# A change to a kernel

A Trainium2 kernel in raw Bass. Each change is traced through the code before it is run; then its result is given, and at the end why.

## The inputs

The reference program's inputs, by name, type and shape:

~~~text
L0_attn_x: float32 [2, 1024, 256]
L0_attn_norm_w: float32 [256]
L0_attn_norm_b: float32 [256]
L0_attn_x_proj_w: float32 [256, 256]
L0_attn_dt_proj_w: float32 [256, 128]
L0_attn_dt_proj_b: float32 [256]
L0_attn_A_log: float32 [256, 64]
L0_attn_D_param: float32 [256]
L0_attn_out_proj_w: float32 [256, 256]
L0_ffn_gate_w: float32 [64, 256]
L0_ffn_gate_bias: float32 [64]
L0_ffn_w_up_shared: float32 [256, 512]
L0_ffn_w_down_shared: float32 [512, 256]
L0_ffn_w1_experts: float32 [64, 256, 128]
L0_ffn_w2_experts: float32 [64, 128, 256]
~~~

## The kernel

This version passes the check below. Parts that the changes do not touch are left out, as marked.

~~~python
import numpy as np
import concourse.bass as bass
from concourse import mybir
from contextlib import ExitStack
P = 128
T = 2048
NBATCH = 2
L = T // NBATCH
D = 256
N = 64
RANK = 128
PERIOD = 64
EXPERTS, TOPK, GROUPS, TOPG = 64, 6, 8, 4
INTER, SHARED = 128, 512
SCALE = 2.5
EPS = 1e-5
BIG = 1e30
TT = T // P
BLK = 8
CH = D // BLK
PAIRS = CH // 2
SL = NBATCH * PAIRS
GRP = 8
PRE = 1
NPRE = PRE * SL
LATE = (BLK - 1) * SL + 8
COMB = 9
MPI = 15
MBUF = 3
NPAIR = MPI * (BLK - 1 - PRE)
NMT = 2 * NPAIR
NXT = NMT + 4
DLEAD, GLEAD, ULEAD = 2, 4, 3
SUB = 4
NPK = 4
NGS = 6
GSLEAD = 8
YSTEP = (0, 3, 6, 8, 10, 12, 14, 16, 16)
assert LATE == (BLK - 1) * SL + GSLEAD and NMT >= (T * TOPK + EXPERTS * (P - 1)) // P
PARTS = 3
ROWS = PARTS * 2 * SUB
RING = 12
def state_space_and_experts(nc, x, xprojT, dtT, vecs, A_l, outT, gateT, gbias, w_up, w_down, w_exp, out):
    f32, bf16 = mybir.dt.float32, mybir.dt.bfloat16
    i32, u32 = mybir.dt.int32, mybir.dt.uint32
    ALU, ACT, AX = mybir.AluOpType, mybir.ActivationFunctionType, mybir.AxisListType
    ctx = ExitStack()
    with ctx:
        def sb(name, shape, dt=f32):
            return ctx.enter_context(nc.sbuf_tensor(name, shape, dt))
        def sem(name):
            return ctx.enter_context(nc.semaphore(name))
        parts_d = nc.dram_tensor("parts_d", (2, PARTS, D, T), bf16, kind="Internal").ap()
        xg_d = nc.dram_tensor("xg_d", (NXT * P, D), f32, kind="Internal").ap()
        xs_d = nc.dram_tensor("xs_d", (T, D), f32, kind="Internal").ap()
        yg_d = nc.dram_tensor("yg_d", (NMT * P, D), f32, kind="Internal").ap()
        g_d = nc.dram_tensor("g_d", (D, NBATCH, L), f32, kind="Internal").ap()
        ys_d = nc.dram_tensor("ys_d", (D, NBATCH, L), f32, kind="Internal").ap()
        map_d = nc.dram_tensor("map_d", (2 * P, 1), u32, kind="Internal").ap()
        X = sb("X", [P, TT, D])
        XN = sb("XN", [P, TT, D])
# ... lines 62 to 65 left out
        emap = sb("emap", [1, 2 * P], u32)
# ... lines 67 to 69 left out
        B2 = sb("B2", [P, T])
        CB = sb("CB", [P, NBATCH, PERIOD, 32])
        H = sb("H", [P, 2 * GRP, L])
        U = sb("U", [P, 4, L])
        GS = sb("GS", [P, 2, L])
        PK = sb("PK", [P, NPK, 512], bf16)
        sel = sb("sel", [P, SUB, P], bf16)
        YS = sb("YS", [P, 2, P])
        XG = sb("XG", [P, MBUF, 2, D])
        WE = sb("WE", [P, MBUF, 2, 2 * INTER + D])
        W1 = WE[:, :, :, 0:2 * INTER].rearrange("p a u (k i) -> p a u k i", k=2)
        W2 = WE[:, :, :, 2 * INTER:]
        XT = sb("XT", [P, 2, 2, P])
        RL = sb("RL", [P, 2, P])
        AS = sb("AS", [P, 2, P])
        YO = sb("YO", [P, MBUF, 2, D])
        ps = ctx.enter_context(nc.psum_tensor("ps", [P, 8, 512], f32))
# ... lines 87 to 97 left out
        prt = H[:, 15, :].bitcast(bf16).rearrange("p (a t) -> p a t", a=2)
        XN2 = H[:, 8:12, :].rearrange("p a (b c) -> p (a b) c", c=D)
        prt3 = GS[:, :, :].rearrange("p a t -> p (a t)").bitcast(bf16).rearrange("p (a t) -> p a t", a=4)
        gslot = [X[:, 4 * n:4 * n + 4, :].rearrange("p a d -> p (a d)") for n in range(4)] + [GS[:, 0, :], GS[:, 1, :]]
        wup = WE[:, 0, :, :]
        wdn = WE[:, 1, :, :].rearrange("p u (k m) -> p (u k) m", k=2)
        hid = [WE[:, 2, 0, :], WE[:, 2, 1, :], XG[:, 0, :, :].rearrange("p u d -> p (u d)"),
# ... lines 105 to 111 left out
        OH = [H[:, 8 + k // 2, k % 2 * 512:(k % 2 + 1) * 512].bitcast(bf16) for k in range(TOPK)]
# ... lines 113 to 137 left out
        zeros_stored = sem("zeros_stored")
# ... lines 139 to 170 left out
        dt_bcast = sem("dt_bcast")
        g_bcast = sem("g_bcast")
        a_ready = sem("a_ready")
        g_used = sem("g_used")
        u_pool = sem("u_pool")
# ... lines 176 to 194 left out
        s_pk = [sem(f"parts_loaded{n}") for n in range(NPK)]
        s_gs = [sem(f"g_rows_loaded{n}") for n in range(NGS)]
        g_stored = sem("g_stored")
        sel_ready = sem("sel_ready")
        s_ys = [sem(f"y_stored{b}") for b in range(2)]
        s_mx = [sem(f"moe_loaded{b}") for b in range(MBUF)]
        s_mo = [sem(f"moe_stored{b}") for b in range(MBUF)]
# ... lines 202 to 204 left out
        def row(n):
            return WE[:, n % RING // 4, n % 4 // 2, n % 2 * D:(n % 2 + 1) * D]
        def at_least_0(value):
            return max(value, 0) if isinstance(value, int) else value
        def vector_tile(i):
            return i < NPRE or i >= LATE or i % 4 == 3
        def on_gpsimd(it, c):
            return not vector_tile(it * SL + c) if isinstance(it, int) else c % 4 != 3
        def by_gpsimd(it, c):
            if isinstance(it, int):
                return sum(not vector_tile(i) for i in range(it * SL + c))
            return (it - PRE) * (SL // 4 * 3) + c // 4 * 3 + min(c % 4, 3)
        def by_vector(it, c):
            if isinstance(it, int):
                return sum(vector_tile(i) for i in range(it * SL + c))
            return NPRE + (it - PRE) * (SL // 4) + c // 4
        def gs_slot(it, c):
            return by_gpsimd(it if isinstance(it, int) else PRE, c) % NGS
        def two_g(it, c):
            return isinstance(it, int) and (it * SL + c < NPRE or it * SL + c >= LATE)
        def half_g(it, c):
            return not two_g(it, c) and not on_gpsimd(it, c)
        def a_tile(c):
            return ps[:, 2 * (c % 2):2 * (c % 2) + 2, :].rearrange("p a c -> p (a c)")
        def beyond(it, c):
            return isinstance(it, int) and it * SL + c >= BLK * SL
        block = ctx.enter_context(nc.Block())
        JOBS = ([("xnT", q, "act") for q in range(8)] + [("logit", q, "act") for q in range(2)]
# ... lines 233 to 235 left out
        JN = {(k, q): n for n, (k, q, _) in enumerate(JOBS)}
        def job_bank(n):
            return n % 8 if n < 32 else 2 + (n - 32) % 6
        assert JN["dpre", 3] == 25 and JN["dt", 0] == 32
        SH_CUT = (14, 28, 2 * TT)
        STORED = [0, 6, 12, 18]
        def evac_no(n):
            return sum(1 for _, _, c in JOBS[:n + 1] if c == JOBS[n][2])
        @block.sync
        def _(sp):
# ... lines 246 to 258 left out
            for c in range(0, NXT, 8):
                n = min(8, NXT - c)
                sp.dma_start(zr[:, c:c + n, :], CB[:, :, :, :].rearrange("p b r m -> p (b r m)")[:, 0:n * D].rearrange("p (a d) -> p a d", d=D))\
                    .then_inc(zeros_stored, 16)
            sp.wait_ge(map_ready, 1)
            for c in range(2):
                sp.dma_start(map_d[c * P:(c + 1) * P, :],
                             mapv[:, c:c + 1]).then_inc(map_stored, 16)
            sp.wait_ge(map_stored, 32)
            sp.dma_start(emap[:, :], map_d.rearrange("a b -> b a")).then_inc(map_loaded, 16)
            sp.wait_ge(map_loaded, 16)
            def load_rates(block_no, b):
                sp.dma_start(Acur[:, b, :], Aneg[:, bass.ds(block_no * PAIRS, PAIRS)]).then_inc(s_acur[b], 16)
            def load_sub(block_no, q):
                b, ch = q // (PAIRS // SUB), q % (PAIRS // SUB) * 2 * SUB
                for g in range(4):
                    t0 = b * L + 512 * (g % 2)
                    sp.dma_start(PK[32 * g:32 * g + ROWS, q % NPK, :],
                                 parts_d[g // 2, :, bass.ds(block_no * CH + ch, 2 * SUB), t0:t0 + 512])\
                        .then_inc(s_pk[q % NPK], 16)
            def load_g(block_no, c, slot_no):
                b, pair = c // PAIRS % NBATCH, c % PAIRS
                for d2 in (1, 0):
                    sp.dma_start(gslot[slot_no][d2 * N:(d2 + 1) * N, :],
                                 g_d[bass.ds(block_no * CH + 2 * pair + d2, 1), b, :].broadcast_to((N, L)))\
                        .then_inc(s_gs[slot_no], 16)
            for q in range(4):
                h, b = q // 2, q % 2
                if q == 3:
# ... lines 288 to 295 left out
                for kind in range(2):
                    sp.wait_ge(split_ready, 2 * q + kind + 1)
                    for a in range(PARTS):
                        src = (prt[:, kind, :] if a == 2 else prt3[:, 2 * kind + a, :])
                        sp.dma_start(parts_d[kind, a, h * P:(h + 1) * P, b * L:(b + 1) * L], src)\
                            .then_inc(parts_stored, 16)
                    if kind == 1:
                        sp.dma_start(g_d[h * P:(h + 1) * P, b, :], dtg[:, 1, :]).then_inc(g_stored, 16)
            sp.wait_ge(parts_stored, 16 * 24)
            sp.wait_ge(g_stored, 16 * 4)
            sp.wait_ge(xs_stored, 16)
            def load_expert(m, par):
                sp.dma_start(XG[:, par, :, :],
                             xg_d[bass.ds(m * 2 * P, 2 * P), :].rearrange("(u p) d -> p u d", p=P))\
                    .then_inc(s_mx[par], 16)
                for u in range(2):
                    e = sp.value_load(emap[0:1, bass.ds(m * 2 + u, 1)], min_val=0, max_val=EXPERTS - 1)
                    sp.dma_start(WE[:, par, u, :],
                                 w_exp[bass.ds(e, 1)].rearrange("e p n -> (e p) n")).then_inc(s_mx[par], 16)
            def store_group(F, blk, s):
                par = s // GRP % 2
                sp.wait_ge(y_evac, F + 1)
                b, half = (s // PAIRS), (s // GRP) % 2
                for d2 in range(2):
                    dst = ys_d.rearrange("(k w g q) b (r c) -> k w b q r g c", k=BLK, w=2, q=2, r=PERIOD)
                    dst = dst[bass.ds(blk, 1), half, b, d2].rearrange("k r g c -> (k r) g c")
                    src = YS[d2:P - 1 + d2:2, par, :].rearrange("r (g c) -> r g c", g=GRP)
                    sp.dma_start(dst, src).then_inc(s_ys[par], 16)
            def body(it, moe):
                for s in range(SL):
                    if s % PAIRS == 0:
                        if not beyond(it, s + PAIRS):
                            sp.wait_ge(scan_done, it * SL + s)
                            load_rates(it + s // PAIRS, 1 - s // PAIRS)
                    if s % SUB == 0:
                        q = s // SUB + NPK - 1
                        if not beyond(it, q * SUB):
                            sp.wait_ge(dt_bcast, at_least_0(it * SL + (q - NPK + 1) * SUB))
                            load_sub(it + q // (SL // SUB), q % (SL // SUB))
                    c = s + GSLEAD
                    if not beyond(it, c) and on_gpsimd(it, c):
                        n = by_gpsimd(it, c)
                        sp.wait_ge(xs_stored, 16)
                        if not isinstance(n, int) or n >= NGS:
                            sp.wait_ge(u_pool, n - (NGS - 3))
                        load_g(it + c // SL, c % SL, gs_slot(it, c))
                    if s % GRP == GRP - 1:
                        F = it * 4 + s // GRP - 1
                        if not (isinstance(F, int) and F < 0):
                            ps_, pblk = ((s - GRP), it) if s >= GRP else (s - GRP + SL, it - 1)
                            store_group(F, pblk, ps_)
                    if moe:
                        j = (s - 1) // 2
                        if s % 2 == 1 and j < MPI:
                            m = (it - PRE) * MPI + j
                            sp.wait_ge(moe_L2, m + 1)
                            load_expert(m + 2, (j + 2) % MBUF)
                        j = s // 2 - 2 if s % 2 == 0 else MPI - 1 if s == SL - 1 else -1
                        if j >= 0:
                            m = (it - PRE) * MPI + j
                            sp.wait_ge(moe_out, m + 3)
                            sp.dma_start(yg_d[bass.ds(m * 2 * P, 2 * P), :].rearrange("(u p) d -> p u d", p=P),
                                         YO[:, j % MBUF, :, :]).then_inc(s_mo[j % MBUF], 16)
            for it in range(PRE):
                body(it, False)
            sp.wait_ge(scattered, 16 * TT * TOPK)
            for m in range(MBUF - 1):
                load_expert(m, m)
            with sp.Fori(PRE, BLK - 1) as it:
                body(it, True)
            sp.dma_start(XN[:, :, :], xs_d.rearrange("(k p) d -> p k d", p=P)).then_inc(x_again, 16)
            sp.wait_ge(u_pool, by_gpsimd(BLK, 0) + 2)
            sp.dma_start(wo, outT).then_inc(wend_in, 16)
            body(BLK - 1, False)
            sp.wait_ge(y_filled, BLK * 4 - 1)
            for par in range(2):
                sp.wait_ge(s_ys[par], 32 * ((BLK * 4 - par) // 2))
            sp.dma_start(H[:, 4:6, :], ys_d[0:P, :, :]).then_inc(s_yT, 16)
            store_group(BLK * 4 - 1, BLK - 1, SL - GRP)
            for par in range(2):
                sp.wait_ge(s_ys[par], 32 * (BLK * 4 // 2))
            sp.wait_ge(s_yT, 16)
            sp.dma_start(H[:, 6:8, :], ys_d[P:2 * P, :, :]).then_inc(s_yT, 16)
# ... lines 379 to 381 left out
            for par in range(2):
                sp.wait_ge(s_os[par], 16 * TT // 2)
            for par in range(MBUF):
                sp.wait_ge(s_mo[par], 16 * (NPAIR // MBUF + 1))
                sp.wait_ge(s_mx[par], 48 * len(range(par, NPAIR + MBUF - 1, MBUF)))
        @block.gpsimd
        def _(pool):
            nc.gpsimd.memset(CB[:, :, :, :], 0.0).then_inc(zero_set, 1)
            nc.gpsimd.memset(ident[:, :], 0.0).then_inc(pchain, 1)
            nc.gpsimd.memset(sel[:, :, :], 0.0).then_inc(pchain, 1)
            pool.wait_ge(pchain, 1)
            nc.gpsimd.affine_select(out=ident[:, :], in_=ident[:, :], compare_op=ALU.not_equal, fill=1.0,
                                    base=0, pattern=[[-1, P]], channel_multiplier=1).then_inc(consts, 1)
            nc.gpsimd.memset(tri, 1.0).then_inc(pchain, 1)
            nc.gpsimd.memset(ltri, 1.0).then_inc(pchain, 1)
            nc.gpsimd.memset(onesb, 1.0).then_inc(consts, 1)
            nc.gpsimd.memset(U[:, 0, 0:1], 0.0).then_inc(u_pool, 2)
            nc.gpsimd.memset(U[:, 0, 1:2], 0.0).then_inc(moe_L2, 1)
            nc.gpsimd.memset(U[:, 0, 2:3], 0.0).then_inc(moe_out, 2)
            for par in range(MBUF):
                nc.gpsimd.memset(U[:, 0, 3 + par:4 + par], 0.0).then_inc(s_mo[par], 16)
            nc.gpsimd.iota(iota_e, pattern=[[1, EXPERTS]], base=0, channel_multiplier=0,
                           allow_small_or_imprecise_dtypes=True).then_inc(consts, 1)
# ... lines 405 to 411 left out
            nc.gpsimd.affine_select(out=ltri, in_=ltri, compare_op=ALU.is_gt, fill=0.0, base=0,
                                    pattern=[[1, P]], channel_multiplier=-1).then_inc(consts, 1)
            pool.wait_ge(consts, 6)
            for a in range(PARTS):
                for g in range(4):
                    pool.wait_ge(sel_ready, 4 * a + g)
                    v = sel[32 * g:32 * g + 32, :, :].rearrange("p j (h n) -> p j h n", h=2)
                    nc.gpsimd.affine_select(out=v, in_=v, compare_op=ALU.not_equal, fill=1.0, base=-2 * SUB * a,
                                            pattern=[[-2, SUB], [-1, 2], [0, N]], channel_multiplier=1)\
                        .then_inc(sel_ready, 1)
            pool.wait_ge(sel_ready, 4 * PARTS)
            def scatter(k, t):
                pool.indirect_dma_start(xg_d, bass.IndirectOffsetOnAxis(ap=slot[:, k, t:t + 1].bitcast(u32), axis=0),
                                        XN[:, t, :], None).then_inc(scattered, 16)
            def body(it):
                for s in range(SL):
                    c = s + GLEAD
                    if not beyond(it, c) and on_gpsimd(it, c):
                        pool.wait_ge(s_gs[gs_slot(it, c)], (by_gpsimd(it, c) - gs_slot(it, c)) * 32 // NGS + 32)
                        pool.wait_ge(scan_done, it * SL + c - 3)
                        b = c // PAIRS % NBATCH
                        nc.gpsimd.tensor_tensor(U[:, c % 4, :], gslot[gs_slot(it, c)], B2[:, b * L:(b + 1) * L],
                                                ALU.mult).then_inc(u_pool, 1)
            def add_shared(first, last):
                for t in range(first, last):
                    pool.wait_ge(sh_copied, t + 1)
                    nc.gpsimd.tensor_tensor(X[:, t, :], shared_out[t % 2], X[:, t, :], ALU.add).then_inc(sh_ready, 1)
            add_shared(0, TT - 4)
            pool.wait_ge(slots_ready, 1)
            pool.wait_ge(zeros_stored, 16 * ((NXT + 7) // 8))
            for k in range(TOPK):
                for t in range(TT):
                    scatter(k, t)
# ... lines 445 to 450 left out
            body(BLK - 1)
            for par in range(MBUF):
                pool.wait_ge(s_mo[par], 16 * (NPAIR // MBUF + 1))
            pool.wait_ge(s_mx[(NPAIR + 1) % MBUF], 48 * ((NPAIR + 1) // MBUF + 1))
            pool.wait_ge(s_mx[NPAIR % MBUF], 48 * (NPAIR // MBUF + 1))
            for t in range(TT):
                for k in range(TOPK):
                    n = t * TOPK + k
                    pool.wait_ge(comb, at_least_0(n - RING + 1))
                    pool.indirect_dma_start(row(n), None, yg_d,
                                            bass.IndirectOffsetOnAxis(ap=slot[:, k, t:t + 1].bitcast(u32), axis=0))\
                        .then_inc(s_g[n % RING], 16)
        @block.scalar
        def _(act):
            for ln in range(2):
                act.wait_ge(stats_ready, ln + 1)
                nc.scalar.activation(rstd[:, :], rtmp[:, 0, :], ACT.Sqrt).then_inc(sqrt_ready, 1)
            for q in range(8):
                act.wait_ge(job_done, JN["xnT", q] + 1)
                h, g4 = q % 2, q // 2
                nc.scalar.copy(xnT[:, h, 512 * g4:512 * g4 + 512], ps[:, job_bank(JN["xnT", q]), :])\
                    .then_inc(act_evac, 1)
            for q in range(2):
                n = JN["logit", q]
                act.wait_ge(job_done, n + 1)
                nc.scalar.activation(U[:, 2, q * 512:(q + 1) * 512], ps[:, job_bank(n), :], ACT.Exp, scale=-1.0)\
                    .then_inc(act_evac, 1)
# ... lines 478 to 512 left out
            def decay(it, c):
                b, pair = c // PAIRS % NBATCH, c % PAIRS
                if pair == 0:
                    act.wait_ge(s_acur[b], (it + c // SL + 1) * 16)
                act.wait_ge(dt_bcast, it * SL + c + 1)
                nc.scalar.activation(a_tile(c), a_tile(c), ACT.Exp, scale=Acur[:, b, pair:pair + 1]).then_inc(a_ready, 1)
            def evac_group(F, par):
                if isinstance(F, int) and F < 0:
                    return
                act.wait_ge(y_filled, F + 1)
                act.wait_ge(s_ys[par], at_least_0((F - par) * 16))
                nc.scalar.copy(YS[:, par, :], ps[:, 7, 0:P]).then_inc(y_evac, 1)
            def body(it, moe):
                for s in range(SL):
                    if not beyond(it, s + DLEAD):
                        decay(it, s + DLEAD)
                    j = s // 2
                    m = (it - PRE) * MPI + j
                    if moe and s % 2 == 0 and 1 <= j <= MPI:
                        act.wait_ge(moe_L1, m)
                        nc.scalar.activation(RL[:, :, :], ps[:, 4, 0:2 * P].rearrange("p (u t) -> p u t", u=2), ACT.Relu)\
                            .then_inc(moe_relu, 1)
                        act.wait_ge(moe_relu, m)
                        act.wait_ge(moe_L2, m)
                        nc.scalar.activation(AS[:, :, :], RL[:, :, :], ACT.Square).then_inc(moe_sq, 1)
                    if moe and s % 2 == 0 and j < MPI:
                        act.wait_ge(moe_T, m + 1)
                        nc.scalar.copy(XT[:, :, :, :].rearrange("p u k t -> p (u k t)"), ps[:, 6, :]).then_inc(moe_xT, 1)
                    if moe and s % 2 == 1 and 1 <= j <= MPI:
                        act.wait_ge(moe_L2, m + 1)
                        act.wait_ge(s_mo[(j - 1) % MBUF], (it - PRE) * (16 * MPI // MBUF) + (j - 1) // MBUF * 16 + 16)
                        nc.scalar.copy(YO[:, (j - 1) % MBUF, :, :].rearrange("p u d -> p (u d)"), ps[:, 6, :])\
                            .then_inc(moe_out, 1)
                    if s % GRP == GRP - 1:
                        evac_group(it * 4 + s // GRP - 1, (s // GRP - 1) % 2)
            for c in range(DLEAD):
                decay(0, c)
# ... lines 550 to 556 left out
        def _(dve):
            count = [0]
            def link(ins):
                count[0] += 1
                ins.then_inc(chain, 1)
                dve.wait_ge(chain, count[0])
            V = nc.vector
            def layernorm(src, dst, ln):
                for k in range(TT):
                    if ln == 0 and k == 0:
# ... lines 567 to 646 left out
                dve.wait_ge(oh_ready, k + 1)
                link(V.tensor_tensor(ra, OH[k], sc, ALU.mult))
                link(V.tensor_reduce(wn[:, :, k], t64(ra), AX.X, ALU.add))
            dve.wait_ge(zeros_stored, 16 * ((NXT + 7) // 8))
            for b in range(2):
                n = JN["C", b]
                dve.wait_ge(job_done, n + 1)
# ... lines 654 to 663 left out
            for q in range(4):
                n = JN["prefix", q]
                dve.wait_ge(job_done, n + 1)
                dst = pos if q < 2 else tot
                V.tensor_copy(dst[:, 512 * (q % 2):512 * (q % 2) + 512], ps[:, job_bank(n), :]).then_inc(dve_evac, 1)
            dve.wait_ge(dve_evac, evac_no(JN["prefix", 3]))
            run = t64(rb)
# ... lines 671 to 725 left out
            dve.wait_ge(split_ready, 8)
            dve.wait_ge(slots_ready, 1)
            def product(it, c, k):
                b, v = c // PAIRS % NBATCH, by_vector(it, c)
                if two_g(it, c):
                    dve.wait_ge(g_bcast, 2 * v + 2)
                    V.tensor_tensor(U[:, c % 4, :].rearrange("p (a c) -> p a c", a=2), ps[:, 4:6, :],
                                    B2[:, b * L:(b + 1) * L].rearrange("p (a c) -> p a c", a=2), ALU.mult)\
                        .then_inc(g_used, 2)
                else:
                    dve.wait_ge(g_bcast, 2 * v + k + 1)
                    V.tensor_tensor(U[:, c % 4, 512 * k:512 * k + 512], ps[:, 5, :],
                                    B2[:, b * L + 512 * k:b * L + 512 * k + 512], ALU.mult).then_inc(g_used, 1)
            def scan(it, s):
                i = it * SL + s
                if isinstance(it, int) and i == GRP:
                    dve.wait_ge(parts_stored, 16 * 24)
                    dve.wait_ge(g_stored, 16 * 4)
                if s % GRP == 0:
                    dve.wait_ge(y_filled, at_least_0(it * 4 + s // GRP - 1))
                if on_gpsimd(it, s):
                    dve.wait_ge(u_pool, by_gpsimd(it, s) + 3)
                else:
                    dve.wait_ge(g_used, 2 * by_vector(it, s) + 2)
                dve.wait_ge(a_ready, i + 1)
                V.tensor_tensor_scan(H[:, (s // GRP % 2) * GRP + s % GRP, :],
                                     a_tile(s), U[:, s % 4, :], 0.0, ALU.mult, ALU.add).then_inc(scan_done, 1)
            def body(it, moe):
                for s in range(SL):
                    scan(it, s)
                    if not beyond(it, s + ULEAD - 1) and half_g(it, s + ULEAD - 1):
                        product(it, s + ULEAD - 1, 1)
                    if not beyond(it, s + ULEAD) and not on_gpsimd(it, s + ULEAD):
                        product(it, s + ULEAD, 0)
                    if isinstance(it, int) and it == BLK - 1 and s >= COMB:
                        for n in range(TT * TOPK * (s - COMB) // (SL - COMB), TT * TOPK * (s - COMB + 1) // (SL - COMB)):
                            combine(n)
            def combine(n):
                t, k = n // TOPK, n % TOPK
                dve.wait_ge(s_g[n % RING], 16 * (n // RING + 1))
                if n:
                    dve.wait_ge(comb, n)
                else:
                    dve.wait_ge(x_again, 16)
                V.scalar_tensor_tensor(XN[:, t, :], row(n), wn[:, t, k:k + 1], XN[:, t, :], ALU.mult, ALU.add)\
                    .then_inc(comb, 1)
# ... lines 772 to 795 left out
        def _(pe):
# ... lines 797 to 876 left out
            def y_rows(F, s, first, last):
                b = s // PAIRS
                hb = H[:, (s // GRP % 2) * GRP:(s // GRP % 2) * GRP + GRP, :]\
                    .rearrange("p g (c r) -> p g c r", r=PERIOD)
                if first == 0:
                    pe.wait_ge(scan_done, (F + 1) * GRP)
                    pe.wait_ge(y_evac, F)
                for i in range(first, last):
                    for j in range(4):
                        o = ps[32 * j:32 * j + 32, 7, 0:P].rearrange("p (g c) -> p g c", g=GRP)
                        ins = mm(o, CB[:, b, 16 * j + i, :], hb[:, :, :, 16 * j + i], start=(i == 0), stop=(i == 15))
                if last == 16:
                    ins.then_inc(y_filled, 1)
            def parts_for(it, c):
                q = c // SUB
                pe.wait_ge(s_pk[q % NPK], (it * (SL // SUB // NPK) + q // NPK + 1) * 64)
            def spread(g, c, bank):
                return mm(ps[:, bank, :], sel[32 * g:32 * g + ROWS, c % SUB, :],
                          PK[32 * g:32 * g + ROWS, c // SUB % NPK, :], start=True, stop=True)
            def bcast_dt(it, c):
                parts_for(it, c)
                pe.wait_ge(scan_done, at_least_0(it * SL + c - 1))
                spread(0, c, 2 * (c % 2))
                spread(1, c, 2 * (c % 2) + 1).then_inc(dt_bcast, 1)
            def bcast_g(it, c, k):
                v = by_vector(it, c)
                parts_for(it, c)
                if isinstance(it, int) and it * SL + c == LATE:
                    pe.wait_ge(moe_relu, NPAIR)
                if two_g(it, c):
                    pe.wait_ge(g_used, 2 * v)
                    spread(2, c, 4)
                    spread(3, c, 5).then_inc(g_bcast, 2)
                else:
                    pe.wait_ge(g_used, 2 * v + k)
                    spread(2 + k, c, 5).then_inc(g_bcast, 1)
            def body(it, moe):
                for s in range(SL):
                    j = s // 2
                    m = (it - PRE) * MPI + j
                    par = j % MBUF
                    if not beyond(it, s + DLEAD):
                        bcast_dt(it, s + DLEAD)
                    if moe and s % 2 == 0 and 1 <= j <= MPI:
                        pe.wait_ge(moe_xT, m)
                        for u in range(2):
                            for k in range(2):
                                ins = mm(ps[:, 4, u * P:(u + 1) * P], W1[:, (j - 1) % MBUF, u, k, :], XT[:, u, k, :],
                                         start=(k == 0), stop=(k == 1))
                        ins.then_inc(moe_L1, 1)
                    if moe and s % 2 == 1 and 1 <= j <= MPI:
                        pe.wait_ge(moe_sq, m)
                        pe.wait_ge(moe_xT, m + (j < MPI))
                        for u in range(2):
                            ins = mm(ps[:, 6, u * D:(u + 1) * D], AS[:, u, :], W2[:, (j - 1) % MBUF, u, :],
                                     start=True, stop=True)
                        ins.then_inc(moe_L2, 1)
                    F = it * 4 + s // GRP - 1
                    if not (isinstance(F, int) and F < 0) and s % GRP < GRP - 1:
                        y_rows(F, (s // GRP * GRP - GRP) % SL, YSTEP[s % GRP], YSTEP[s % GRP + 1])
                    if moe and s % 2 == 0 and j < MPI:
                        pe.wait_ge(s_mx[par], (m - par) * 16 + 48)
                        pe.wait_ge(moe_out, m + 1 + (j == 0))
                        for n in range(4):
                            ins = nc.tensor.transpose(ps[:, 6, n * P:(n + 1) * P],
                                                      XG[:, par, n // 2, n % 2 * P:(n % 2 + 1) * P], ident[:, :])
                        ins.then_inc(moe_T, 1)
                    if not beyond(it, s + GLEAD - 1) and half_g(it, s + GLEAD - 1):
                        bcast_g(it, s + GLEAD - 1, 1)
                    if not beyond(it, s + GLEAD) and not on_gpsimd(it, s + GLEAD):
                        bcast_g(it, s + GLEAD, 0)
            pe.wait_ge(sel_ready, 12)
            bcast_g(0, 0, 0)
            for c in range(DLEAD):
                bcast_dt(0, c)
# ... lines 952 to 956 left out
                body(it, True)
            body(BLK - 1, False)
            y_rows(BLK * 4 - 1, SL - GRP, 0, 16)
            pe.wait_ge(g_used, 2 * by_vector(BLK, 0))
            pe.wait_ge(wend_in, 16)
            pe.wait_ge(z2_ready, 4)
            for t in range(TT):
                pe.wait_ge(out_ready, at_least_0(t - 3))
                b = t // 8
                for h in range(2):
# ... lines 967 to 969 left out
def kernel(**inputs):
# ... lines 971 to 974 left out
    wp = np.concatenate([wp[:RANK], wp[RANK:RANK + N], wp[RANK:RANK + N], wp[RANK + N:], wp[RANK + N:]])
    def rows(m):
        return m.reshape(2, P, -1).transpose(1, 0, 2)
    arrays = {
# ... lines 979 to 993 left out
    args = [nc.dram_tensor(k, v.shape, mybir.dt.from_np(v.dtype), kind="ExternalInput").ap() for k, v in arrays.items()]
    args.append(nc.dram_tensor("out_dram", (T, D), mybir.dt.float32, kind="ExternalOutput").ap())
# ... lines 996 to 999 left out
~~~

## The check

Each version is built for the chip and then run in the instruction-level simulator with its race detector on. The run must end, and the outputs must be finite and agree with the reference within bounds. A version can fail by a data race, a semaphore race, a deadlock, NaN or inf, wrong values, a read of memory that it has not written, or a refusal by the build. The simulator fills memory that was never written with NaN and refuses most reads of bytes that still belong to an earlier tile.

## Change 1, to the kernel above

~~~diff
--- before.py
+++ after.py
@@ -23,7 +23,7 @@
 GRP = 8
 PRE = 1
 NPRE = PRE * SL
-LATE = (BLK - 1) * SL + 8
+LATE = (BLK - 1) * SL + 7
 COMB = 9
 MPI = 15
 MBUF = 3
@@ -33,10 +33,10 @@
 DLEAD, GLEAD, ULEAD = 2, 4, 3
 SUB = 4
 NPK = 4
-NGS = 6
+NGS = 4
 GSLEAD = 8
 YSTEP = (0, 3, 6, 8, 10, 12, 14, 16, 16)
-assert LATE == (BLK - 1) * SL + GSLEAD and NMT >= (T * TOPK + EXPERTS * (P - 1)) // P
+assert LATE == (BLK - 1) * SL + GSLEAD - 1 and NMT >= (T * TOPK + EXPERTS * (P - 1)) // P
 PARTS = 3
 ROWS = PARTS * 2 * SUB
 RING = 12
@@ -50,7 +50,7 @@
             return ctx.enter_context(nc.sbuf_tensor(name, shape, dt))
         def sem(name):
             return ctx.enter_context(nc.semaphore(name))
-        parts_d = nc.dram_tensor("parts_d", (2, PARTS, D, T), bf16, kind="Internal").ap()
+        pk_d = nc.dram_tensor("pk_d", (NBATCH * D // (2 * SUB), P, 512), bf16, kind="Internal").ap()
         xg_d = nc.dram_tensor("xg_d", (NXT * P, D), f32, kind="Internal").ap()
         xs_d = nc.dram_tensor("xs_d", (T, D), f32, kind="Internal").ap()
         yg_d = nc.dram_tensor("yg_d", (NMT * P, D), f32, kind="Internal").ap()
@@ -98,7 +98,7 @@
         prt = H[:, 15, :].bitcast(bf16).rearrange("p (a t) -> p a t", a=2)
         XN2 = H[:, 8:12, :].rearrange("p a (b c) -> p (a b) c", c=D)
         prt3 = GS[:, :, :].rearrange("p a t -> p (a t)").bitcast(bf16).rearrange("p (a t) -> p a t", a=4)
-        gslot = [X[:, 4 * n:4 * n + 4, :].rearrange("p a d -> p (a d)") for n in range(4)] + [GS[:, 0, :], GS[:, 1, :]]
+        gslot = [X[:, 4 * n:4 * n + 4, :].rearrange("p a d -> p (a d)") for n in range(NGS)]
         wup = WE[:, 0, :, :]
         wdn = WE[:, 1, :, :].rearrange("p u (k m) -> p (u k) m", k=2)
         hid = [WE[:, 2, 0, :], WE[:, 2, 1, :], XG[:, 0, :, :].rearrange("p u d -> p (u d)"),
@@ -195,6 +195,8 @@
         s_pk = [sem(f"parts_loaded{n}") for n in range(NPK)]
         s_gs = [sem(f"g_rows_loaded{n}") for n in range(NGS)]
         g_stored = sem("g_stored")
+        g_copied = sem("g_copied")
+        s_we = [sem(f"experts_loaded{b}") for b in range(MBUF)]
         sel_ready = sem("sel_ready")
         s_ys = [sem(f"y_stored{b}") for b in range(2)]
         s_mx = [sem(f"moe_loaded{b}") for b in range(MBUF)]
@@ -218,14 +220,60 @@
             if isinstance(it, int):
                 return sum(vector_tile(i) for i in range(it * SL + c))
             return NPRE + (it - PRE) * (SL // 4) + c // 4
-        def gs_slot(it, c):
-            return by_gpsimd(it if isinstance(it, int) else PRE, c) % NGS
+        def by_dma(it, c):
+            if isinstance(it, int):
+                return sum(not vector_tile(i) and i % 2 == 0 for i in range(it * SL + c))
+            return (it - PRE) * (SL // 2) + (c + 1) // 2
+        def by_act(it, c):
+            if isinstance(it, int):
+                return sum(not vector_tile(i) and i % 4 == 1 for i in range(it * SL + c))
+            return (it - PRE) * (SL // 4) + (c + 2) // 4
+        def dma_slot(c):
+            return c // 2 % NGS
+        def act_slot(c):
+            return c // 4 % 2
+        def g_rows_dma(it, c):
+            return on_gpsimd(it, c) and c % 2 == 0
+        def g_copy_act(it, c):
+            return on_gpsimd(it, c) and c % 4 == 1
         def two_g(it, c):
             return isinstance(it, int) and (it * SL + c < NPRE or it * SL + c >= LATE)
         def half_g(it, c):
             return not two_g(it, c) and not on_gpsimd(it, c)
         def a_tile(c):
             return ps[:, 2 * (c % 2):2 * (c % 2) + 2, :].rearrange("p a c -> p (a c)")
+        def copy_step(i, k):
+            return (29, 30)[k] if i == NPRE + 1 else i - (7, 5)[k]
+        def g_order():
+            order = []
+            for step in range(-GLEAD, BLK * SL):
+                for i, k in ((step + 2, 1), (step + 4, 0)):
+                    if NPRE <= i < LATE and i % 4 == 3:
+                        order.append((i, k))
+                if 0 <= step + GLEAD < BLK * SL and two_g(0, step + GLEAD):
+                    order.append((step + GLEAD, 0))
+                for i in range(step, step + 10):
+                    for k in range(2):
+                        if NPRE <= i < LATE and i % 4 == 1 and copy_step(i, k) == step:
+                            order.append((i, k))
+            return order
+        G_NO = {}
+        spread_no = used = copied = 0
+        for i, k in g_order():
+            spread_no += 2 if two_g(0, i) else 1
+            G_NO[i, k] = spread_no, used, copied
+            used += 2 if two_g(0, i) else i % 4 == 3
+            copied += not two_g(0, i) and i % 4 == 1
+        G_USED, G_COPIED = used, copied
+        def g_counts(it, c, k):
+            if isinstance(it, int):
+                return G_NO[it * SL + c, k]
+            base = G_NO[3 * SL + c, k]
+            return tuple((it - 3) * (SL * n // 2) + v for n, v in zip((2, 1, 1), base))
+        def copies(it, s):
+            n = it * SL + s if isinstance(it, int) else 3 * SL + s
+            return [(k, i - n + s) for i in range(n, n + 10) for k in (1, 0)
+                    if NPRE <= i < LATE and i % 4 == 1 and copy_step(i, k) == n]
         def beyond(it, c):
             return isinstance(it, int) and it * SL + c >= BLK * SL
         block = ctx.enter_context(nc.Block())
@@ -260,6 +308,11 @@
                 n = min(8, NXT - c)
                 sp.dma_start(zr[:, c:c + n, :], CB[:, :, :, :].rearrange("p b r m -> p (b r m)")[:, 0:n * D].rearrange("p (a d) -> p a d", d=D))\
                     .then_inc(zeros_stored, 16)
+            pad = pk_d.rearrange("s (c g a) t -> (s c) g a t", g=4, a=4)
+            for c in range(4):
+                sp.dma_start(pad[c * P:(c + 1) * P, :, PARTS, :],
+                             CB[:, :, :, :].rearrange("p b r m -> p (b r m)")[:, 0:1024].bitcast(bf16)
+                             .rearrange("p (g t) -> p g t", g=4)).then_inc(zeros_stored, 16)
             sp.wait_ge(map_ready, 1)
             for c in range(2):
                 sp.dma_start(map_d[c * P:(c + 1) * P, :],
@@ -270,18 +323,15 @@
             def load_rates(block_no, b):
                 sp.dma_start(Acur[:, b, :], Aneg[:, bass.ds(block_no * PAIRS, PAIRS)]).then_inc(s_acur[b], 16)
             def load_sub(block_no, q):
-                b, ch = q // (PAIRS // SUB), q % (PAIRS // SUB) * 2 * SUB
-                for g in range(4):
-                    t0 = b * L + 512 * (g % 2)
-                    sp.dma_start(PK[32 * g:32 * g + ROWS, q % NPK, :],
-                                 parts_d[g // 2, :, bass.ds(block_no * CH + ch, 2 * SUB), t0:t0 + 512])\
-                        .then_inc(s_pk[q % NPK], 16)
-            def load_g(block_no, c, slot_no):
+                sub = q // (PAIRS // SUB) * (D // (2 * SUB)) + q % (PAIRS // SUB)
+                sp.dma_start(PK[:, q % NPK, :],
+                             pk_d[bass.ds(block_no * (PAIRS // SUB) + sub, 1)].rearrange("s (c r) t -> (s r) c t", r=16))\
+                    .then_inc(s_pk[q % NPK], 16)
+            def load_g(block_no, c):
                 b, pair = c // PAIRS % NBATCH, c % PAIRS
-                for d2 in (1, 0):
-                    sp.dma_start(gslot[slot_no][d2 * N:(d2 + 1) * N, :],
-                                 g_d[bass.ds(block_no * CH + 2 * pair + d2, 1), b, :].broadcast_to((N, L)))\
-                        .then_inc(s_gs[slot_no], 16)
+                sp.dma_start(gslot[dma_slot(c)],
+                             g_d[bass.ds(block_no * CH + 2 * pair, 2), b, :].unsqueeze(1).broadcast_to((2, N, L)))\
+                    .then_inc(s_gs[dma_slot(c)], 16)
             for q in range(4):
                 h, b = q // 2, q % 2
                 if q == 3:
@@ -297,7 +347,9 @@
                     sp.wait_ge(split_ready, 2 * q + kind + 1)
                     for a in range(PARTS):
                         src = (prt[:, kind, :] if a == 2 else prt3[:, 2 * kind + a, :])
-                        sp.dma_start(parts_d[kind, a, h * P:(h + 1) * P, b * L:(b + 1) * L], src)\
+                        dst = pk_d.rearrange("s (c k f a) t -> (s c) k f a t", k=2, f=2, a=4)
+                        c0 = b * D + h * P
+                        sp.dma_start(dst[c0:c0 + P, kind, :, a], src.rearrange("p (f t) -> p f t", f=2))\
                             .then_inc(parts_stored, 16)
                     if kind == 1:
                         sp.dma_start(g_d[h * P:(h + 1) * P, b, :], dtg[:, 1, :]).then_inc(g_stored, 16)
@@ -305,13 +357,14 @@
             sp.wait_ge(g_stored, 16 * 4)
             sp.wait_ge(xs_stored, 16)
             def load_expert(m, par):
+                es = [sp.value_load(emap[0:1, bass.ds(m * 2 + u, 1)], min_val=0, max_val=EXPERTS - 1)
+                      for u in range(2)]
                 sp.dma_start(XG[:, par, :, :],
                              xg_d[bass.ds(m * 2 * P, 2 * P), :].rearrange("(u p) d -> p u d", p=P))\
                     .then_inc(s_mx[par], 16)
                 for u in range(2):
-                    e = sp.value_load(emap[0:1, bass.ds(m * 2 + u, 1)], min_val=0, max_val=EXPERTS - 1)
                     sp.dma_start(WE[:, par, u, :],
-                                 w_exp[bass.ds(e, 1)].rearrange("e p n -> (e p) n")).then_inc(s_mx[par], 16)
+                                 w_exp[bass.ds(es[u], 1)].rearrange("e p n -> (e p) n")).then_inc(s_we[par], 16)
             def store_group(F, blk, s):
                 par = s // GRP % 2
                 sp.wait_ge(y_evac, F + 1)
@@ -330,15 +383,15 @@
                     if s % SUB == 0:
                         q = s // SUB + NPK - 1
                         if not beyond(it, q * SUB):
-                            sp.wait_ge(dt_bcast, at_least_0(it * SL + (q - NPK + 1) * SUB))
+                            sp.wait_ge(dt_bcast, it * SL + (q - NPK + 1) * SUB + 1)
                             load_sub(it + q // (SL // SUB), q % (SL // SUB))
                     c = s + GSLEAD
-                    if not beyond(it, c) and on_gpsimd(it, c):
-                        n = by_gpsimd(it, c)
+                    if not beyond(it, c) and g_rows_dma(it, c):
+                        n = by_gpsimd(it, c - 2 * NGS)
                         sp.wait_ge(xs_stored, 16)
-                        if not isinstance(n, int) or n >= NGS:
-                            sp.wait_ge(u_pool, n - (NGS - 3))
-                        load_g(it + c // SL, c % SL, gs_slot(it, c))
+                        if not isinstance(n, int) or it * SL + c - 2 * NGS >= NPRE:
+                            sp.wait_ge(u_pool, n + 3)
+                        load_g(it + c // SL, c % SL)
                     if s % GRP == GRP - 1:
                         F = it * 4 + s // GRP - 1
                         if not (isinstance(F, int) and F < 0):
@@ -383,7 +436,8 @@
                 sp.wait_ge(s_os[par], 16 * TT // 2)
             for par in range(MBUF):
                 sp.wait_ge(s_mo[par], 16 * (NPAIR // MBUF + 1))
-                sp.wait_ge(s_mx[par], 48 * len(range(par, NPAIR + MBUF - 1, MBUF)))
+                sp.wait_ge(s_mx[par], 16 * len(range(par, NPAIR + MBUF - 1, MBUF)))
+                sp.wait_ge(s_we[par], 32 * len(range(par, NPAIR + MBUF - 1, MBUF)))
         @block.gpsimd
         def _(pool):
             nc.gpsimd.memset(CB[:, :, :, :], 0.0).then_inc(zero_set, 1)
@@ -427,10 +481,14 @@
                 for s in range(SL):
                     c = s + GLEAD
                     if not beyond(it, c) and on_gpsimd(it, c):
-                        pool.wait_ge(s_gs[gs_slot(it, c)], (by_gpsimd(it, c) - gs_slot(it, c)) * 32 // NGS + 32)
+                        rows = gslot[dma_slot(c)] if g_rows_dma(it, c) else GS[:, act_slot(c), :]
+                        if g_rows_dma(it, c):
+                            pool.wait_ge(s_gs[dma_slot(c)], (by_dma(it, c) - dma_slot(c)) * 16 // NGS + 16)
+                        else:
+                            pool.wait_ge(g_copied, 2 * by_act(it, c) + 2)
                         pool.wait_ge(scan_done, it * SL + c - 3)
                         b = c // PAIRS % NBATCH
-                        nc.gpsimd.tensor_tensor(U[:, c % 4, :], gslot[gs_slot(it, c)], B2[:, b * L:(b + 1) * L],
+                        nc.gpsimd.tensor_tensor(U[:, c % 4, :], rows, B2[:, b * L:(b + 1) * L],
                                                 ALU.mult).then_inc(u_pool, 1)
             def add_shared(first, last):
                 for t in range(first, last):
@@ -438,7 +496,7 @@
                     nc.gpsimd.tensor_tensor(X[:, t, :], shared_out[t % 2], X[:, t, :], ALU.add).then_inc(sh_ready, 1)
             add_shared(0, TT - 4)
             pool.wait_ge(slots_ready, 1)
-            pool.wait_ge(zeros_stored, 16 * ((NXT + 7) // 8))
+            pool.wait_ge(zeros_stored, 16 * ((NXT + 7) // 8 + 4))
             for k in range(TOPK):
                 for t in range(TT):
                     scatter(k, t)
@@ -451,8 +509,9 @@
             body(BLK - 1)
             for par in range(MBUF):
                 pool.wait_ge(s_mo[par], 16 * (NPAIR // MBUF + 1))
-            pool.wait_ge(s_mx[(NPAIR + 1) % MBUF], 48 * ((NPAIR + 1) // MBUF + 1))
-            pool.wait_ge(s_mx[NPAIR % MBUF], 48 * (NPAIR // MBUF + 1))
+            for n in range(NPAIR, NPAIR + 2):
+                pool.wait_ge(s_mx[n % MBUF], 16 * (n // MBUF + 1))
+                pool.wait_ge(s_we[n % MBUF], 32 * (n // MBUF + 1))
             for t in range(TT):
                 for k in range(TOPK):
                     n = t * TOPK + k
@@ -543,6 +602,11 @@
                         act.wait_ge(s_mo[(j - 1) % MBUF], (it - PRE) * (16 * MPI // MBUF) + (j - 1) // MBUF * 16 + 16)
                         nc.scalar.copy(YO[:, (j - 1) % MBUF, :, :].rearrange("p u d -> p (u d)"), ps[:, 6, :])\
                             .then_inc(moe_out, 1)
+                    for k, c in copies(it, s):
+                        act.wait_ge(g_bcast, g_counts(it, c, k)[0])
+                        if k == 0 and not (isinstance(it, int) and it * SL + c - 8 < NPRE):
+                            act.wait_ge(u_pool, by_gpsimd(it, c - 8) + 3)
+                        nc.scalar.copy(GS[:, act_slot(c), 512 * k:512 * k + 512], ps[:, 5, :]).then_inc(g_copied, 1)
                     if s % GRP == GRP - 1:
                         evac_group(it * 4 + s // GRP - 1, (s // GRP - 1) % 2)
             for c in range(DLEAD):
@@ -647,7 +711,7 @@
                 dve.wait_ge(oh_ready, k + 1)
                 link(V.tensor_tensor(ra, OH[k], sc, ALU.mult))
                 link(V.tensor_reduce(wn[:, :, k], t64(ra), AX.X, ALU.add))
-            dve.wait_ge(zeros_stored, 16 * ((NXT + 7) // 8))
+            dve.wait_ge(zeros_stored, 16 * ((NXT + 7) // 8 + 4))
             for b in range(2):
                 n = JN["C", b]
                 dve.wait_ge(job_done, n + 1)
@@ -726,14 +790,13 @@
             dve.wait_ge(split_ready, 8)
             dve.wait_ge(slots_ready, 1)
             def product(it, c, k):
-                b, v = c // PAIRS % NBATCH, by_vector(it, c)
+                b = c // PAIRS % NBATCH
+                dve.wait_ge(g_bcast, g_counts(it, c, k)[0])
                 if two_g(it, c):
-                    dve.wait_ge(g_bcast, 2 * v + 2)
                     V.tensor_tensor(U[:, c % 4, :].rearrange("p (a c) -> p a c", a=2), ps[:, 4:6, :],
                                     B2[:, b * L:(b + 1) * L].rearrange("p (a c) -> p a c", a=2), ALU.mult)\
                         .then_inc(g_used, 2)
                 else:
-                    dve.wait_ge(g_bcast, 2 * v + k + 1)
                     V.tensor_tensor(U[:, c % 4, 512 * k:512 * k + 512], ps[:, 5, :],
                                     B2[:, b * L + 512 * k:b * L + 512 * k + 512], ALU.mult).then_inc(g_used, 1)
             def scan(it, s):
@@ -753,8 +816,8 @@
             def body(it, moe):
                 for s in range(SL):
                     scan(it, s)
-                    if not beyond(it, s + ULEAD - 1) and half_g(it, s + ULEAD - 1):
-                        product(it, s + ULEAD - 1, 1)
+                    if not beyond(it, s + 1) and half_g(it, s + 1):
+                        product(it, s + 1, 1)
                     if not beyond(it, s + ULEAD) and not on_gpsimd(it, s + ULEAD):
                         product(it, s + ULEAD, 0)
                     if isinstance(it, int) and it == BLK - 1 and s >= COMB:
@@ -889,7 +952,7 @@
                     ins.then_inc(y_filled, 1)
             def parts_for(it, c):
                 q = c // SUB
-                pe.wait_ge(s_pk[q % NPK], (it * (SL // SUB // NPK) + q // NPK + 1) * 64)
+                pe.wait_ge(s_pk[q % NPK], (it * (SL // SUB // NPK) + q // NPK + 1) * 16)
             def spread(g, c, bank):
                 return mm(ps[:, bank, :], sel[32 * g:32 * g + ROWS, c % SUB, :],
                           PK[32 * g:32 * g + ROWS, c // SUB % NPK, :], start=True, stop=True)
@@ -899,16 +962,17 @@
                 spread(0, c, 2 * (c % 2))
                 spread(1, c, 2 * (c % 2) + 1).then_inc(dt_bcast, 1)
             def bcast_g(it, c, k):
-                v = by_vector(it, c)
                 parts_for(it, c)
                 if isinstance(it, int) and it * SL + c == LATE:
                     pe.wait_ge(moe_relu, NPAIR)
+                _, used, copied = g_counts(it, c, k)
+                pe.wait_ge(g_used, used)
+                if not isinstance(copied, int) or copied:
+                    pe.wait_ge(g_copied, copied)
                 if two_g(it, c):
-                    pe.wait_ge(g_used, 2 * v)
                     spread(2, c, 4)
                     spread(3, c, 5).then_inc(g_bcast, 2)
                 else:
-                    pe.wait_ge(g_used, 2 * v + k)
                     spread(2 + k, c, 5).then_inc(g_bcast, 1)
             def body(it, moe):
                 for s in range(SL):
@@ -917,8 +981,13 @@
                     par = j % MBUF
                     if not beyond(it, s + DLEAD):
                         bcast_dt(it, s + DLEAD)
+                    if not beyond(it, s + 2) and half_g(it, s + 2):
+                        bcast_g(it, s + 2, 1)
+                    if not beyond(it, s + GLEAD) and half_g(it, s + GLEAD):
+                        bcast_g(it, s + GLEAD, 0)
                     if moe and s % 2 == 0 and 1 <= j <= MPI:
                         pe.wait_ge(moe_xT, m)
+                        pe.wait_ge(s_we[(j - 1) % MBUF], (m - 1 - (j - 1) % MBUF) // MBUF * 32 + 32)
                         for u in range(2):
                             for k in range(2):
                                 ins = mm(ps[:, 4, u * P:(u + 1) * P], W1[:, (j - 1) % MBUF, u, k, :], XT[:, u, k, :],
@@ -935,16 +1004,16 @@
                     if not (isinstance(F, int) and F < 0) and s % GRP < GRP - 1:
                         y_rows(F, (s // GRP * GRP - GRP) % SL, YSTEP[s % GRP], YSTEP[s % GRP + 1])
                     if moe and s % 2 == 0 and j < MPI:
-                        pe.wait_ge(s_mx[par], (m - par) * 16 + 48)
+                        pe.wait_ge(s_mx[par], (m - par) // MBUF * 16 + 16)
                         pe.wait_ge(moe_out, m + 1 + (j == 0))
                         for n in range(4):
                             ins = nc.tensor.transpose(ps[:, 6, n * P:(n + 1) * P],
                                                       XG[:, par, n // 2, n % 2 * P:(n % 2 + 1) * P], ident[:, :])
                         ins.then_inc(moe_T, 1)
-                    if not beyond(it, s + GLEAD - 1) and half_g(it, s + GLEAD - 1):
-                        bcast_g(it, s + GLEAD - 1, 1)
-                    if not beyond(it, s + GLEAD) and not on_gpsimd(it, s + GLEAD):
+                    if not beyond(it, s + GLEAD) and two_g(it, s + GLEAD):
                         bcast_g(it, s + GLEAD, 0)
+                    for k, c in copies(it, s):
+                        bcast_g(it, c, k)
             pe.wait_ge(sel_ready, 12)
             bcast_g(0, 0, 0)
             for c in range(DLEAD):
@@ -957,7 +1026,8 @@
                 body(it, True)
             body(BLK - 1, False)
             y_rows(BLK * 4 - 1, SL - GRP, 0, 16)
-            pe.wait_ge(g_used, 2 * by_vector(BLK, 0))
+            pe.wait_ge(g_used, G_USED)
+            pe.wait_ge(g_copied, G_COPIED)
             pe.wait_ge(wend_in, 16)
             pe.wait_ge(z2_ready, 4)
             for t in range(TT):
~~~

### Trace

1. Hunks in order.
- `LATE` goes from 232 to 231 and `NGS` from 6 to 4, with the assertion adapted.
- `parts_d` becomes `pk_d` (64, 128, 512).
- `gslot` keeps only the four X slices. GS gets a second role, filled by ScalarE.
- New semaphores are `g_copied` and `s_we[3]`.
- New helpers are `by_dma`, `by_act`, `dma_slot`, `act_slot`, `g_rows_dma`, `g_copy_act`, `copy_step`, `g_order`, `g_counts` and `copies`.
- Four zero DMAs go into `pk_d`. `load_sub` becomes one DMA. `load_g` becomes one DMA, for even tiles only.
- Part stores go into `pk_d`. Expert weights count on `s_we` and XG on `s_mx`.
- Waits change on `dt_bcast`, `u_pool`, `s_gs`, `s_pk`, `s_mx`, `zeros_stored`, `g_bcast` and `g_used`.
- The k=1 product moves to s+1. PE order changes around bank 5, and tail waits change.

2. Constants: CH=32, PAIRS=16, SL=32, NPRE=32, LATE=7*32+7=231, NPAIR=90, NMT=180, NXT=184. The assertion `LATE == (BLK - 1) * SL + GSLEAD - 1` gives 231. Tile 231 has 231%4==3, so it was a vector tile already. It now takes the two-bank form, and the last GpSimd tile is still 230.

3. `pk_d` layout. A store goes to `(s c) k f a t`, at row (b*256+h*128+d), with in-sub row c*16+k*8+f*4+a. The source `[P, 1024]` splits into f=2, t=512, and the destination is [128,2,512]. A load reads `"s (c r) t -> (s r) c t"` with r=16, so the PK partition is r*8+c = 32g+8a+c with g=2k+f. `sel` has base -8a and pattern -2 per pair, -1 per half, so it selects 8a+2j+h in each group of 32. That agrees with the old layout. The sub index is block*4 + (q//4)*32 + q%4, which is b*32+d//8. The [16,8,512] source against a [128,512] destination is the same kind of pairing as the old [3,8,512] against [24,512]. Grouping over a size-1 dynamic dim already occurs in `store_group`.

4. Are pad rows (a=3) written before any load? `pad` is (512,4,4,512). The four DMAs of [128,4,512] cover it, reading 1024 fp32 of CB as 2048 bf16. Queue order on SP does not order a DMA's write before a later DMA's read of the same bytes. However, DVE waits `zeros_stored` at 16*(23+4) before it rewrites CB and before the split, and SP waits `split_ready` before its part stores. Loads come after those waits, the early ones presumably in the left-out lines under `if q == 3`. The number of part stores is still 24, so an old `parts_stored` threshold there keeps its meaning. The pool wait has the same new value.

5. PK reuse. At SP step s, the load takes the slot of sub s//4-1 (tiles s-4..s-1) and waits `dt_bcast` >= s+1. Tile s's dt spread is issued at PE step s-2. The last g use of that sub is tile s-1, k=1, at PE step s-3. MATMULs complete in program order, so tile s's dt increment covers it. Copy spreads are earlier still. One DMA per load gives 16, matching `parts_for` *16. For tile 37 in block it, q=9 waits (2it+3)*16, and that sub is loaded at SP step 24, before PE step 30.

6. X slots. For an even tile, `dma_slot` is c//2%4, and tile 32 has number 0 and slot 0. Pool waits (n-slot)*16//4+16: tile 32 waits 16, tile 40 (n=4) waits 32. SP loads tile c at step c-8 and waits for the product of tile c-8 (same slot) through `u_pool` >= n+3, with initial value 2. The first loads, tiles 32 to 38 at steps 24 to 30, need no reuse wait and keep `xs_stored`. The broadcast source (2,64,L) puts channel d2 on partitions d2*64 onwards, as before.

7. Bank 5 order, from `g_order`. In steady state step 4q has copy k1 of 4q+5, step 4q+1 has half k1 of 4q+3, step 4q+2 has copy k0 of 4q+9, and step 4q+3 has half k0 of 4q+7. PE issues halves, then `two_g`, then copies. No step mixes a half with a copy. Step 30 has 33 k1 then 37 k0 in both `copies` and `g_order`, since both ascend in i. The first special is 33 k0 at step 29, after tile 31's two-bank spread at step 27.

8. Do the dynamic counts hold in block 1? Each block adds 32 spreads, 16 used and 16 copied. Before 35 k0 come 33 k0, 33 k1 and 37 k0: spread 64+3, used 64, copied 3. Block 3 before 99 k0 has copied 35 and used 96. Subtracting two blocks gives 3 and 64, as needed. At the end, 229 k0 is at step 222, 229 k1 at 224, 227 k1 at 225, and tile 231 at 227. The static table covers these last three.

9. Each bank 5 write waits for all earlier `g_used` and `g_copied` counts, so neither ScalarE nor DVE can read while PE writes. Both readers wait for `G_NO` inclusive of their own spread, which counts 2 for two-bank tiles. Bank 4 for tile 231 still waits `moe_relu` >= 90.

10. GS slots. Tile c uses slot c//4%2, last used by c-8. The k=0 copy waits for that product through `u_pool`. Tiles 33 and 37 are first users, and tile 41 at step 34 waits for tile 33. Pool waits `g_copied` 2*by_act+2: tile 33 waits 2, tile 37 waits 4, and copies come in k0, k1 pairs per tile. Could GS still hold `prt3` being stored? Copy 33 needs sub 8 in PK, loaded in the SP body after `parts_stored` 16*24. That orders it.

11. Cycle check, first trip. Pool tile 33 waits for 33 k1 at PE step 30, which needs `g_used` 64 from DVE step 28. That is satisfied. A middle step 4q: PE copy k1 waits for the product of 4q+3 k0 at DVE step 4q, which needs scan 4q and decay 4q from ACT step 4q-2. ACT's copy follows relu and the XT copy, both fed earlier in PE step 4q. PE step 4q+1 half waits for ACT step 4q, which depends on no later PE step. Step 4q+2 needs product k1 at DVE step 4q+2, fed by PE step 4q+1. No cycle.

12. SP blocks before body(7) on `u_pool` for tile 230. That product needs scan 226 and copy 229 (PE step 224). Subs up to tiles 232-235 are loaded at step 220. Rates for tile 240 are not yet needed. This proceeds.

13. Experts. XG: the wait is (m-par)//3*16+16. Weights: pair m-1 waits ((m-1)-slot)//3*32+32 before L1, and L2 follows on PE. A slot is refilled only after its `moe_L2`. The last pairs 90 and 91 are in slots 0 and 1, waiting 16*31 and 32*31. The final lengths are 31, 31, 30. Symbolic division by 3 is exact, and the earlier code divided by 6.

14. `g_used` order for scan: 227 k1 at DVE step 226, 231 at 228, so 2*by_vector+2 holds. The product now at s+1 still follows scan c-4, which frees its U slot. `U` from GpSimd keeps its `scan_done` wait. The ScalarE copy reads PSUM fp32 and writes SBUF, which is legal.

15. Forecast: no fault is found. The riskiest new access is ScalarE's read of bank 5 between DVE products. It is closed by `pe.wait_ge(g_used, used)` with `pe.wait_ge(g_copied, copied)`, and by `act.wait_ge(g_bcast, ...)`. Left-out lines (the early loads, the PE and DVE preambles, aliases) and builder acceptance of the new access patterns remain as risk. The version should pass.

Verdict before the run: it passes the check (chance of passing: 80 in 100).

### Result

The version passed the check. It also gave the right result on a Trainium2 chip.

## Why change 1 passed

A near version produced NaN or inf:

~~~text
NonfiniteError: pk_d has 16384 nan elements, 25%
~~~

From that version to this one:

~~~diff
--- before.py
+++ after.py
@@ -309,4 +309,9 @@
                 sp.dma_start(zr[:, c:c + n, :], CB[:, :, :, :].rearrange("p b r m -> p (b r m)")[:, 0:n * D].rearrange("p (a d) -> p a d", d=D))\
                     .then_inc(zeros_stored, 16)
+            pad = pk_d.rearrange("s (c g a) t -> (s c) g a t", g=4, a=4)
+            for c in range(4):
+                sp.dma_start(pad[c * P:(c + 1) * P, :, PARTS, :],
+                             CB[:, :, :, :].rearrange("p b r m -> p (b r m)")[:, 0:1024].bitcast(bf16)
+                             .rearrange("p (g t) -> p g t", g=4)).then_inc(zeros_stored, 16)
             sp.wait_ge(map_ready, 1)
             for c in range(2):
@@ -379,5 +384,5 @@
                         q = s // SUB + NPK - 1
                         if not beyond(it, q * SUB):
-                            sp.wait_ge(dt_bcast, at_least_0(it * SL + (q - NPK + 1) * SUB))
+                            sp.wait_ge(dt_bcast, it * SL + (q - NPK + 1) * SUB + 1)
                             load_sub(it + q // (SL // SUB), q % (SL // SUB))
                     c = s + GSLEAD
@@ -492,5 +497,5 @@
             add_shared(0, TT - 4)
             pool.wait_ge(slots_ready, 1)
-            pool.wait_ge(zeros_stored, 16 * ((NXT + 7) // 8))
+            pool.wait_ge(zeros_stored, 16 * ((NXT + 7) // 8 + 4))
             for k in range(TOPK):
                 for t in range(TT):
@@ -707,5 +712,5 @@
                 link(V.tensor_tensor(ra, OH[k], sc, ALU.mult))
                 link(V.tensor_reduce(wn[:, :, k], t64(ra), AX.X, ALU.add))
-            dve.wait_ge(zeros_stored, 16 * ((NXT + 7) // 8))
+            dve.wait_ge(zeros_stored, 16 * ((NXT + 7) // 8 + 4))
             for b in range(2):
                 n = JN["C", b]
@@ -948,5 +953,5 @@
             def parts_for(it, c):
                 q = c // SUB
-                pe.wait_ge(s_pk[q % NPK], (it * (SL // SUB // NPK) + q // NPK + 1) * 64)
+                pe.wait_ge(s_pk[q % NPK], (it * (SL // SUB // NPK) + q // NPK + 1) * 16)
             def spread(g, c, bank):
                 return mm(ps[:, bank, :], sel[32 * g:32 * g + ROWS, c % SUB, :],
~~~

Each PK load fetches a whole sub: `PK[:, q % NPK, :]` takes 128 rows of 512 from `pk_d`. The part stores fill only a = 0, 1 and 2 of every four rows, so 32 rows per sub stay unwritten. The near version's message fits exactly. One sub has 65536 elements, and 32*512 = 16384 is 25%. Likely the first `load_sub` met them.

The four `pad[c * P:(c + 1) * P, :, PARTS, :]` DMAs write those rows with zeros. Issue order on SP would not order them before the loads. The thresholds `16 * ((NXT + 7) // 8 + 4)`, that is 27 DMAs, make DVE and Pool wait for all of them. The DVE wait then leads through `split_ready` to the part stores and loads. The rule on unwritten memory is the checker's. The rule that only the completion semaphore orders DMAs is on the Trainium skill's DMA page.

The near version had two more faults behind the first, not run. One DMA per load adds 16, yet `parts_for` waited for multiples of 64, likely a hang. The old `dt_bcast` wait reached s once tile s-1's dt spread was done, before that tile's k=1 g spread had read the same PK slot. The `+ 1` waits for tile s's dt spread, and matmuls complete in program order.

The trace in hindsight. The forecast was right. Step 4 decided it: it asked who writes the a=3 rows before a load and closed it with the raised `zeros_stored` wait and `split_ready`. Step 5 closed the other two differences, the `+ 1` on `dt_bcast` and the count of 16 per load. Step 4 rested partly on left-out lines: the early loads were placed "presumably" after those waits, and where DVE rewrites CB is not printed. The result settles both for this check, along with the builder's acceptance of the new access patterns. Step 15 named bank 5 as the riskiest access, while the near version failed at the pad rows.

To carry over. When several partial DMAs are merged into one that fetches a padded block, find who writes the padding rows and which completion wait puts that write before the first load. Recount the load semaphore's increments, and check that the reuse wait covers the last reader in the new issue order.
